# Split-precision float32r matmuls for two stages of the spectral mixer, with reworked inverse-H tables, buffers and handshakes

A Trainium2 kernel in raw Bass, reviewed for correctness before it was run.

## The reference

~~~python
import numpy as np
import jax
import jax.numpy as jnp
def _softmax(x, axis=-1):
    return jax.nn.softmax(x, axis=axis)
def _gelu(x):
    return jax.nn.gelu(x, approximate=True)
def _silu(x):
    return jax.nn.silu(x)
def _sigmoid(x):
    return jax.nn.sigmoid(x)
def _layernorm(x, axis=-1, eps=1e-5):
    m = jnp.mean(x, axis=axis, keepdims=True)
    v = jnp.var(x, axis=axis, keepdims=True)
    return (x - m) / jnp.sqrt(v + eps)
def _scatter_add(tgt, idx, src, axis=0):
    return tgt.at[idx].add(src)
def _segment_sum(src, seg, n):
    return jax.ops.segment_sum(src, seg, n)
kernel_name = 'mk_conv_seq_d1_conv_nhwc768_a02469'
def setup_inputs(seed: int = 0):
    np.random.seed(seed)
    _w = jnp.asarray
    def _rec_inputs():
        import jax
        import jax.numpy as jnp
        _gk = jax.random.key(seed)
        x = -4.65e-05 + 0.9999 * jax.random.normal(jax.random.fold_in(_gk, 1), (4, 128, 128, 768), jnp.float32)
        return x
    x = _rec_inputs()
    def _L0_conv_setup():
        import jax, jax.numpy as jnp
        import numpy as np
        NUM_HEADS = 8
        HIDDEN_SIZE = 768
        BLOCK = HIDDEN_SIZE // NUM_HEADS
        FACTOR = 1
        LAMBDA = 0.01
        FRACTION = 1.0
        SCALE = 0.02
        def softshrink(x, lambd):
            return jnp.where(x > lambd, x - lambd, jnp.where(x < -lambd, x + lambd, jnp.zeros_like(x)))
        key = jax.random.key(seed)
        k = jax.random.split(key, 5)
        B, H, W = (4, 128, 128)
        x = jax.random.normal(k[0], (B, H, W, HIDDEN_SIZE), dtype=jnp.float32)
        w1 = SCALE * jax.random.normal(k[1], (2, NUM_HEADS, BLOCK, BLOCK * FACTOR), dtype=jnp.float32)
        b1 = SCALE * jax.random.normal(k[2], (2, NUM_HEADS, BLOCK * FACTOR), dtype=jnp.float32)
        w2 = SCALE * jax.random.normal(k[3], (2, NUM_HEADS, BLOCK * FACTOR, BLOCK), dtype=jnp.float32)
        b2 = SCALE * jax.random.normal(k[4], (2, NUM_HEADS, BLOCK), dtype=jnp.float32)
        return {'x': x, 'w1': w1, 'b1': b1, 'w2': w2, 'b2': b2}
    _L0_conv_all = _L0_conv_setup()
    _L0_conv_in = {k: v for k, v in _L0_conv_all.items() if k in ('w1', 'b1', 'w2', 'b2', )}
    del _L0_conv_all
    return {
        "x": x,
        "L0_conv_w1": _L0_conv_in["w1"],
        "L0_conv_b1": _L0_conv_in["b1"],
        "L0_conv_w2": _L0_conv_in["w2"],
        "L0_conv_b2": _L0_conv_in["b2"],
    }
def reference(x, L0_conv_w1, L0_conv_b1, L0_conv_w2, L0_conv_b2):
    import jax
    import jax.numpy as jnp
    def _L0_conv_ref(x, w1, b1, w2, b2):
        import jax, jax.numpy as jnp
        import numpy as np
        NUM_HEADS = 8
        HIDDEN_SIZE = 768
        BLOCK = HIDDEN_SIZE // NUM_HEADS
        FACTOR = 1
        LAMBDA = 0.01
        FRACTION = 1.0
        SCALE = 0.02
        def softshrink(x, lambd):
            return jnp.where(x > lambd, x - lambd, jnp.where(x < -lambd, x + lambd, jnp.zeros_like(x)))
        bias = x
        dtype = x.dtype
        xf32 = x.astype(jnp.float32)
        B, H, W, C = x.shape
        xs = jnp.fft.rfft2(xf32, axes=(1, 2))
        Wm = W // 2 + 1
        xs = xs.reshape(B, H, Wm, NUM_HEADS, BLOCK)
        total_modes = H // 2 + 1
        kept = int(total_modes * FRACTION)
        lo, hi = (total_modes - kept, min(total_modes + kept, H))
        wk = min(kept, Wm)
        xr = jnp.real(xs[:, lo:hi, :wk])
        xi = jnp.imag(xs[:, lo:hi, :wk])
        o1r = jax.nn.relu(jnp.einsum('bxyhi,hio->bxyho', xr, w1[0]) - jnp.einsum('bxyhi,hio->bxyho', xi, w1[1]) + b1[0])
        o1i = jax.nn.relu(jnp.einsum('bxyhi,hio->bxyho', xi, w1[0]) + jnp.einsum('bxyhi,hio->bxyho', xr, w1[1]) + b1[1])
        o2r = jnp.einsum('bxyho,hoi->bxyhi', o1r, w2[0]) - jnp.einsum('bxyho,hoi->bxyhi', o1i, w2[1]) + b2[0]
        o2i = jnp.einsum('bxyho,hoi->bxyhi', o1i, w2[0]) + jnp.einsum('bxyho,hoi->bxyhi', o1r, w2[1]) + b2[1]
        zr = jnp.zeros((B, H, Wm, NUM_HEADS, BLOCK), dtype=jnp.float32).at[:, lo:hi, :wk].set(o2r)
        zi = jnp.zeros((B, H, Wm, NUM_HEADS, BLOCK), dtype=jnp.float32).at[:, lo:hi, :wk].set(o2i)
        out_c = softshrink(zr, LAMBDA) + 1j * softshrink(zi, LAMBDA)
        out_c = out_c.reshape(B, H, Wm, C)
        out = jnp.fft.irfft2(out_c, s=(H, W), axes=(1, 2))
        return out.astype(dtype) + bias
    def _gn(v, G=32, eps=1e-5):
        B_, H_, W_, C_ = v.shape
        g = v.reshape(B_, H_, W_, G, C_ // G)
        m = jnp.mean(g, axis=(1, 2, 4), keepdims=True)
        s = jnp.var(g, axis=(1, 2, 4), keepdims=True)
        return ((g - m) / jnp.sqrt(s + eps)).reshape(v.shape)
    def _ln_c(v, eps=1e-6):
        m = jnp.mean(v, axis=-1, keepdims=True)
        s = jnp.var(v, axis=-1, keepdims=True)
        return (v - m) / jnp.sqrt(s + eps)
    def _ln_t(v, eps=1e-5):
        m = jnp.mean(v, axis=-1, keepdims=True)
        s = jnp.var(v, axis=-1, keepdims=True)
        return (v - m) / jnp.sqrt(s + eps)
    def _to_tokens(v):
        B_, H_, W_, C_ = v.shape
        return v.reshape(B_, H_ * W_, C_)
    def _from_tokens(t, like):
        return t.reshape(like.shape)
    x = _L0_conv_ref(x, L0_conv_w1, L0_conv_b1, L0_conv_w2, L0_conv_b2)
    return x
_drawn_inputs = setup_inputs
def setup_inputs(seed=0):
    import zlib
    import numpy as np
    out = dict(_drawn_inputs(seed))
    spreads = {}
    factors = {'L0_conv_b1': 200.0, 'L0_conv_b2': 200.0}
    for name, (base, spread) in spreads.items():
        noise = np.random.default_rng([zlib.crc32(name.encode()), seed]).standard_normal(out[name].shape)
        drawn = base * np.exp(spread * noise) if base else spread * noise
        out[name] = jnp.asarray(drawn.astype(out[name].dtype))
    for name, factor in factors.items():
        out[name] = (out[name] * factor).astype(out[name].dtype)
    return out
~~~

## The kernel before

This version passed the check below.

~~~python
import concourse.bass as bass
from concourse import mybir
from contextlib import ExitStack
def fourier_mixer_kernel(nc, x, w1, b1, w2, b2, f_w, f_h, g_h, g_w, mirror, turn, out):
    F32 = mybir.dt.float32
    ALU = mybir.AluOpType
    ACT = mybir.ActivationFunctionType
    IMAGES, H, W, CHANNELS = x.shape
    HEADS, C = w1.shape[1], w1.shape[2]
    P = 128
    assert H == W == P
    HALF = P // 2
    LAMBDA = 0.01
    NCOS, NSIN = HALF + 1, HALF - 1
    GC = 4
    GROUPS = C // GC
    A_BANKS = 4
    CK = 4
    CHUNKS = [[0, HALF]] + [list(range(k, min(k + CK, HALF))) for k in range(1, HALF, CK)]
    NCH = len(CHUNKS)
    DK = 2
    MERGED = 1
    BANKS_OF = [[(0, 0, DK)]]
    for ks in CHUNKS[1:]:
        BANKS_OF.append([(1 + sum(map(len, BANKS_OF)) + i, k, min(DK, len(ks) - k))
                         for i, k in enumerate(range(0, len(ks), DK))])
    NB = 1 + sum(map(len, BANKS_OF))
    assert NB % 2 == 0
    LOADS = 4
    HL = H // LOADS
    PAIRS = HEADS // 2
    with ExitStack() as ctx:
        def sb(name, shape, dt=F32):
            return ctx.enter_context(nc.sbuf_tensor(name, shape, dt))
        def sem(name):
            return ctx.enter_context(nc.semaphore(name))
        tile = [sb(f"tile{s}", [P, H, C]) for s in range(2)]
        spec = sb("spec", [P, P + HALF, C])
        real_z = sb("real_z", [P, 2, 2, C])
        xr = [sb(f"xr{i}", [C, CK, P]) for i in range(2)]
        xi = [sb(f"xi{i}", [C, CK, P]) for i in range(2)]
        o_r = [sb(f"o_r{i}", [C + 1, CK, P]) for i in range(2)]
        o_i = [sb(f"o_i{i}", [C, CK, P]) for i in range(2)]
        above = [sb(f"above{i}", [P, 2, DK * C]) for i in range(2)]
        u = [sb(f"u{i}", [P, GC, H]) for i in range(2)]
        w1t = [sb(f"w1t{s}", [C, 3, C]) for s in range(2)]
        w2a = [sb(f"w2a{s}", [C + 1, 2, C]) for s in range(2)]
        w2b = [sb(f"w2b{s}", [C, 2, C]) for s in range(2)]
        b1t = [sb(f"b1t{s}", [C, 2]) for s in range(2)]
        fw = sb("fw", [P, P])
        fh = sb("fh", [P, P])
        gh = sb("gh", [P, P])
        gw = sb("gw", [P, P])
        mir = sb("mir", [P, 3, P])
        sgn = sb("sgn", [P, 2])
        low = sb("low", [P, 1])
        minus = sb("minus", [C, C])
        started = sb("started", [P, 1])
        ones = sb("ones", [P, DK + 1, C])
        bank = [ctx.enter_context(nc.psum_tensor(f"bank{i}", [P, 512], F32)) for i in range(8)]
        b_bank = bank[0:4]
        c_bank = bank[4:6]
        d_bank = bank[6:8]
        consts_in = sem("consts_in")
        set_once = sem("set_once")
        x_loaded = [sem(f"x_loaded{s}") for s in range(2)]
        x_stored = [sem(f"x_stored{s}") for s in range(2)]
        w_loaded = [sem(f"w_loaded{s}") for s in range(2)]
        w_ready = [sem(f"w_ready{s}") for s in range(2)]
        a_done = sem("a_done")
        y_ready = sem("y_ready")
        b_done = sem("b_done")
        b_copied = sem("b_copied")
        x_ready = sem("x_ready")
        c_done = sem("c_done")
        o_ready = sem("o_ready")
        d_done = sem("d_done")
        above_ready = sem("above_ready")
        z_ready = sem("z_ready")
        z_doubled = sem("z_doubled")
        e_done = sem("e_done")
        e_copied = sem("e_copied")
        u_ready = sem("u_ready")
        f_done = sem("f_done")
        added = sem("added")
        x_v = x.rearrange("b h w (g s c) -> b g s w h c", s=2, c=C)
        out_v = out.rearrange("b h w (g s c) -> b g s w h c", s=2, c=C)
        w1_v = w1.rearrange("r (g s) i o -> g s i r o", s=2)
        b1_v = b1.rearrange("r (g s) o -> g s o r", s=2)
        w2_v = w2.rearrange("r (g s) i o -> g s r i o", s=2)
        b2_v = b2.rearrange("r (g s) (a o) -> g s a r o", s=2, a=1)
        W_DMAS = 6
        block = ctx.enter_context(nc.Block())
        @block.sync
        def _(sp):
            for dst, src in ((fw, f_w), (fh, f_h), (gh, g_h), (gw, g_w), (mir, mirror), (sgn, turn)):
                sp.dma_start(dst[:], src).then_inc(consts_in, 16)
            with sp.Fori(0, IMAGES) as b:
                with sp.Fori(0, PAIRS) as g:
                    t = b * PAIRS + g
                    for s in range(2):
                        sp.wait_ge(x_stored[s], t * (16 * LOADS) + 1)
                        for q in range(LOADS):
                            sp.dma_start(tile[s][:, q * HL:(q + 1) * HL, :],
                                         x_v[b, g, s, :, q * HL:(q + 1) * HL, :]).then_inc(x_loaded[s], 16)
                        sp.dma_start(w1t[s][:, 0:2, :], w1_v[g, s]).then_inc(w_loaded[s], 16)
                        sp.dma_start(b1t[s][:], b1_v[g, s], allow_slow_non_contiguous=True).then_inc(w_loaded[s], 16)
                        for r in range(2):
                            sp.dma_start(w2a[s][0:C, r, :], w2_v[g, s, r]).then_inc(w_loaded[s], 16)
                        sp.dma_start(w2b[s][:, 1, :], w2_v[g, s, 0]).then_inc(w_loaded[s], 16)
                        sp.dma_start(w2a[s][C:C + 1, :, :], b2_v[g, s]).then_inc(w_loaded[s], 16)
        @block.gpsimd
        def _(pool):
            nc.gpsimd.memset(low[:], -LAMBDA)
            nc.gpsimd.memset(minus[:], -1.0)
            nc.gpsimd.memset(ones[:], 1.0).then_inc(set_once, 1)
            pool.wait_ge(set_once, 1)
            with pool.Fori(0, IMAGES * PAIRS) as t:
                for s in range(2):
                    pool.wait_ge(w_loaded[s], (t + 1) * (16 * W_DMAS))
                    nc.gpsimd.tensor_tensor(w1t[s][:, 2, :], w1t[s][:, 1, :], minus[:], ALU.mult)
                    nc.gpsimd.tensor_tensor(w2b[s][:, 0, :], w2a[s][0:C, 1, :], minus[:],
                                            ALU.mult).then_inc(w_ready[s], 1)
                    for k in range(1, NCH):
                        for j, k0, m in BANKS_OF[k]:
                            ky = CHUNKS[k][k0]
                            if j == MERGED + 1:
                                ky, m = 0, m + 1
                            pool.wait_ge(z_ready, (t * 2 + s) * NB + (j + 1))
                            real = spec[:, ky:ky + m, :]
                            last = nc.gpsimd.tensor_tensor(spec[:, P + ky:P + ky + m, :], real,
                                                           ones[:, 0:m, :], ALU.mult)
                    last.then_inc(z_doubled, 1)
        @block.tensor
        def _(pe):
            def stage_a(n, s):
                for g in range(GROUPS):
                    if g >= A_BANKS:
                        pe.wait_ge(y_ready, n * GROUPS + (g - A_BANKS + 1))
                    for c in range(GC):
                        last = nc.tensor.matmul(b_bank[g % A_BANKS][:, c * P:(c + 1) * P],
                                                tile[s][:, :, g * GC + c], fw[:], start=True, stop=True)
                    last.then_inc(a_done, 1)
            def stage_b(n, s, k):
                if k == 0:
                    pe.wait_ge(y_ready, (n + 1) * GROUPS)
                if k >= 2:
                    pe.wait_ge(x_ready, n * NCH + (k - 1))
                re, im = b_bank[2 * (k % 2)], b_bank[2 * (k % 2) + 1]
                for i, ky in enumerate(CHUNKS[k]):
                    last = nc.tensor.matmul(re[0:C, i * P:(i + 1) * P], spec[:, ky, :], fh[:],
                                            start=True, stop=True)
                    if k:
                        last = nc.tensor.matmul(im[0:C, i * P:(i + 1) * P], spec[:, HALF + ky, :], fh[:],
                                                start=True, stop=True)
                last.then_inc(b_done, 1)
            def stage_c(n, s, k):
                pe.wait_ge(x_ready, n * NCH + (k + 1))
                if k:
                    pe.wait_ge(o_ready, n * NCH + k)
                m = len(CHUNKS[k])
                r, i = xr[k % 2][:, 0:m, :], xi[k % 2][:, 0:m, :]
                W1 = w1t[s]
                for o, (a, b) in zip(c_bank, (((0, r), (2, i)), ((0, i), (1, r)))):
                    nc.tensor.matmul(o[0:C, 0:m * P], W1[:, a[0], :], a[1], start=True, stop=False)
                    last = nc.tensor.matmul(o[0:C, 0:m * P], W1[:, b[0], :], b[1], start=False, stop=True)
                last.then_inc(c_done, 1)
            def stage_d(n, s, k):
                pe.wait_ge(o_ready, n * NCH + (k + 1))
                for j, k0, m in BANKS_OF[k]:
                    if j >= 2:
                        pe.wait_ge(z_ready, n * NB + (j - 1))
                    else:
                        pe.wait_ge(added, n * GROUPS + 1)
                    o = d_bank[j % 2][:, 0:2 * m * C].rearrange("p (r k c) -> p k r c", r=2, c=C)
                    for i in range(m):
                        nc.tensor.matmul(o[:, i], o_r[k % 2][:, k0 + i, :], w2a[s][:], start=True, stop=False)
                        last = nc.tensor.matmul(o[:, i], o_i[k % 2][:, k0 + i, :], w2b[s][:],
                                                start=False, stop=True)
                    last.then_inc(d_done, 1)
            def merge_real(n):
                pe.wait_ge(z_ready, n * NB + 1)
                o = d_bank[MERGED % 2]
                pe.wait_ge(added, n * GROUPS + 1)
                even, odd, minus_odd = mir[:, 0, :], mir[:, 1, :], mir[:, 2, :]
                nc.tensor.matmul(o[:, 0:C], even, real_z[:, 0, 0, :], start=True, stop=False)
                nc.tensor.matmul(o[:, 0:C], minus_odd, real_z[:, 1, 1, :], start=False, stop=True)
                nc.tensor.matmul(o[:, C:2 * C], even, real_z[:, 0, 1, :], start=True, stop=False)
                nc.tensor.matmul(o[:, C:2 * C], odd, real_z[:, 1, 0, :], start=False,
                                 stop=True).then_inc(d_done, 1)
            def stage_e(n, g):
                if g == 0:
                    pe.wait_ge(z_ready, (n + 1) * NB)
                    pe.wait_ge(z_doubled, n + 1)
                if g >= 2:
                    pe.wait_ge(u_ready, n * GROUPS + (g - 1))
                o = c_bank[g % 2][:, :].rearrange("p (c h) -> p c h", c=GC)
                for c in range(GC):
                    nc.tensor.matmul(o[:, c, 0:NCOS], spec[:, 0:P, g * GC + c], gh[:, 0:NCOS],
                                     start=True, stop=True)
                    last = nc.tensor.matmul(o[:, c, NCOS:P], spec[:, HALF:, g * GC + c], gh[:, NCOS:P],
                                            start=True, stop=True)
                last.then_inc(e_done, 1)
            def stage_f(n, g):
                pe.wait_ge(u_ready, n * GROUPS + (g + 1))
                if g >= 2:
                    pe.wait_ge(added, n * GROUPS + g)
                nc.tensor.matmul(d_bank[g % 2][:, :], gw[:], u[g % 2][:], start=True,
                                 stop=True).then_inc(f_done, 1)
            pe.wait_ge(consts_in, 16 * 6)
            pe.wait_ge(added, 1)
            with pe.Fori(0, IMAGES * PAIRS) as t:
                for s in range(2):
                    n = t * 2 + s
                    pe.wait_ge(x_loaded[s], (t + 1) * (16 * LOADS))
                    stage_a(n, s)
                    pe.wait_ge(w_ready[s], t + 1)
                    for k in range(-2, NCH):
                        if k + 2 < NCH:
                            stage_b(n, s, k + 2)
                        if 0 <= k + 1 < NCH:
                            stage_c(n, s, k + 1)
                        if k == 1:
                            merge_real(n)
                        if k >= 0:
                            stage_d(n, s, k)
                    for g in range(-2, GROUPS):
                        if g >= 0:
                            stage_f(n, g)
                        if g + 2 < GROUPS:
                            stage_e(n, g + 2)
        @block.scalar
        def _(act):
            def copy_y(n, g):
                act.wait_ge(a_done, n * GROUPS + (g + 1))
                nc.scalar.activation(spec[:, 0:P, g * GC:(g + 1) * GC].rearrange("p k c -> p c k"),
                                     b_bank[g % A_BANKS][:, :].rearrange("p (c k) -> p c k", c=GC),
                                     ACT.Copy).then_inc(y_ready, 1)
            def copy_b(n, k):
                act.wait_ge(b_done, n * NCH + (k + 1))
                m = len(CHUNKS[k])
                r, i = xr[k % 2][:, 0:m, :], xi[k % 2][:, 0:m, :]
                re, im = (b_bank[2 * (k % 2) + j][0:C, 0:m * P].rearrange("c (k m) -> c k m", k=m)
                          for j in range(2))
                nc.scalar.activation(r[:, :, 0:NCOS], re[:, :, 0:NCOS], ACT.Copy)
                if k:
                    nc.scalar.activation(i[:, :, 0:NCOS], im[:, :, 0:NCOS], ACT.Copy).then_inc(b_copied, 1)
                else:
                    nc.scalar.activation(r[:, :, NCOS:P], re[:, :, 1:HALF], ACT.Copy)
                    nc.scalar.activation(i[:, :, NCOS:P], re[:, :, NCOS:P], ACT.Copy).then_inc(b_copied, 1)
            def relu(n, s, k):
                act.wait_ge(c_done, n * NCH + (k + 1))
                m = len(CHUNKS[k])
                for j, o in enumerate((o_r, o_i)):
                    last = nc.scalar.activation(o[k % 2][0:C, 0:m, :], c_bank[j][0:C, 0:m * P], ACT.Relu,
                                                bias=b1t[s][:, j:j + 1])
                last.then_inc(o_ready, 1)
            def shrink_above(n, k):
                for j, _, m in BANKS_OF[k]:
                    act.wait_ge(d_done, n * NB + (j + 1))
                    nc.scalar.activation(above[j % 2][:, :, 0:m * C], d_bank[j % 2][:, 0:2 * m * C], ACT.Relu,
                                         bias=low[:]).then_inc(above_ready, 1)
            def copy_e(n, g):
                act.wait_ge(e_done, n * GROUPS + (g + 1))
                if g >= 2:
                    act.wait_ge(f_done, n * GROUPS + (g - 1))
                nc.scalar.activation(u[g % 2][:, :, 0:NCOS],
                                     c_bank[g % 2][:, :].rearrange("p (c h) -> p c h", c=GC)[:, :, 0:NCOS],
                                     ACT.Copy).then_inc(e_copied, 1)
            act.wait_ge(set_once, 1)
            with act.Fori(0, IMAGES) as b:
                with act.Fori(0, PAIRS) as p:
                    t = b * PAIRS + p
                    for s in range(2):
                        n = t * 2 + s
                        for g in range(GROUPS):
                            copy_y(n, g)
                        act.wait_ge(w_loaded[s], (t + 1) * (16 * W_DMAS))
                        for k in range(-2, NCH):
                            if k + 2 < NCH:
                                copy_b(n, k + 2)
                            if 0 <= k + 1 < NCH:
                                relu(n, s, k + 1)
                            if k >= 0:
                                shrink_above(n, k)
                        for g in range(GROUPS):
                            copy_e(n, g)
                        act.wait_ge(added, (n + 1) * GROUPS + 1)
                        for q in range(LOADS):
                            act.dma_start(out_v[b, p, s, :, q * HL:(q + 1) * HL, :],
                                          tile[s][:, q * HL:(q + 1) * HL, :]).then_inc(x_stored[s], 16)
            for s in range(2):
                act.wait_ge(x_stored[s], 16 * LOADS * IMAGES * PAIRS + 1)
        @block.vector
        def _(dve):
            def combine_b(n, k):
                dve.wait_ge(b_copied, n * NCH + (k + 1))
                m = len(CHUNKS[k])
                r, i = xr[k % 2][:, 0:m, :], xi[k % 2][:, 0:m, :]
                re, im = (b_bank[2 * (k % 2) + j][0:C, 0:m * P].rearrange("c (k m) -> c k m", k=m)
                          for j in range(2))
                plus, minus, sin = slice(1, HALF), slice(NCOS, P), slice(NCOS, P)
                if k == 0:
                    nc.vector.memset(i[:, :, 0:NCOS:HALF], 0.0)
                    nc.vector.tensor_scalar(i[:, :, plus], re[:, :, sin], -1.0, None,
                                            ALU.mult).then_inc(x_ready, 1)
                    return
                nc.vector.tensor_tensor(r[:, :, minus], r[:, :, plus], im[:, :, sin], ALU.subtract)
                nc.vector.tensor_tensor(i[:, :, minus], i[:, :, plus], re[:, :, sin], ALU.add)
                nc.vector.tensor_tensor(r[:, :, plus], r[:, :, plus], im[:, :, sin], ALU.add)
                nc.vector.tensor_tensor(i[:, :, plus], i[:, :, plus], re[:, :, sin],
                                        ALU.subtract).then_inc(x_ready, 1)
            def shrink(n, k):
                for i, (j, k0, m) in enumerate(BANKS_OF[k]):
                    dve.wait_ge(above_ready, n * (NB - 1) + (j + 1 if j == 0 else j))
                    if k == 0:
                        dst = real_z[:, :, :, :].rearrange("p r k c -> p r (k c)")
                    else:
                        ky = CHUNKS[k][k0]
                        dst = spec[:, 0:P, :].rearrange("p (r k) c -> p r (k c)", r=2)[:, :, ky * C:(ky + m) * C]
                    nc.vector.scalar_tensor_tensor(
                        dst, d_bank[j % 2][:, 0:2 * m * C].rearrange("p (r c) -> p r c", r=2), LAMBDA,
                        above[j % 2][:, :, 0:m * C], ALU.add, ALU.min).then_inc(z_ready, 1)
            def copy_merged(n):
                dve.wait_ge(d_done, n * NB + (MERGED + 1))
                nc.vector.tensor_copy(spec[:, 0:P:HALF, :],
                                      d_bank[MERGED % 2][:, 0:2 * C].rearrange("p (r c) -> p r c", r=2)
                                      ).then_inc(z_ready, 1)
            def combine_e(n, g):
                dve.wait_ge(e_copied, n * GROUPS + (g + 1))
                o = u[g % 2]
                sin = c_bank[g % 2][:, :].rearrange("p (c h) -> p c h", c=GC)[:, :, NCOS:P]
                nc.vector.scalar_tensor_tensor(o[:, :, P - 1:HALF:-1], sin, sgn[:, 1:2], o[:, :, 1:HALF],
                                               ALU.mult, ALU.add)
                nc.vector.scalar_tensor_tensor(o[:, :, 1:HALF], sin, sgn[:, 0:1], o[:, :, 1:HALF],
                                               ALU.mult, ALU.add).then_inc(u_ready, 1)
            def add_x(n, s, g):
                dve.wait_ge(f_done, n * GROUPS + (g + 1))
                dst = tile[s][:, :, g * GC:(g + 1) * GC].rearrange("p h c -> p c h")
                nc.vector.tensor_tensor(dst, dst, d_bank[g % 2][:, :].rearrange("p (c h) -> p c h", c=GC),
                                        ALU.add).then_inc(added, 1)
            for i in range(2):
                nc.vector.memset(o_r[i][C:C + 1, :, :], 1.0).then_inc(x_stored[i], 1)
            nc.vector.memset(started[:], 0.0).then_inc(added, 1)
            dve.wait_ge(consts_in, 16 * 6)
            with dve.Fori(0, IMAGES * PAIRS) as t:
                for s in range(2):
                    n = t * 2 + s
                    for k in range(-2, NCH):
                        if k + 2 < NCH:
                            combine_b(n, k + 2)
                        if k == 1:
                            copy_merged(n)
                        if k >= 0:
                            shrink(n, k)
                    for g in range(-2, GROUPS):
                        if g >= 0:
                            add_x(n, s, g)
                        if g + 2 < GROUPS:
                            combine_e(n, g + 2)
_INS = ["x", "L0_conv_w1", "L0_conv_b1", "L0_conv_w2", "L0_conv_b2"]
def _tables(p):
    import numpy as np
    half = p // 2
    angle = 2 * np.pi * (np.outer(np.arange(p), np.arange(half + 1)) % p) / p
    cos, sin = np.cos(angle), np.sin(angle)
    kx = np.concatenate([np.arange(half + 1), -np.arange(1, half)])
    f_w = np.concatenate([cos[:, :half + 1], -sin[:, 1:half]], 1)
    f_h = np.concatenate([cos, sin[:, 1:half]], 1)
    back = 2 * np.pi * (np.outer(kx, np.arange(half + 1)) % p) / p
    g_h = np.concatenate([np.cos(back), np.sin(back)[:, 1:half]], 1)
    g_w = 2 * f_w.T / p ** 2
    g_w[0] /= 2
    g_w[half] /= 2
    partner = np.array([list(kx % p).index((-k) % p) for k in kx])
    same, swap = np.eye(p), np.eye(p)[partner]
    even, odd = (same + swap) / 2, (same - swap) / 2
    mirror = np.stack([even, odd.T, -odd.T], 1)
    turn = np.ones((p, 2))
    turn[:half, 0] = -1
    turn[half:, 1] = -1
    return {k: np.ascontiguousarray(v, np.float32) for k, v in
            dict(f_w=f_w, f_h=f_h, g_h=g_h, g_w=g_w, mirror=mirror, turn=turn).items()}
def kernel(**inputs):
    import numpy as _np
    import concourse.bacc as _bacc
    from concourse import mybir as _mybir
    from concourse.bass_utils import run_bass_kernel_spmd as _run
    nc = _bacc.Bacc("TRN2", target_bir_lowering=False, num_devices=1)
    arrays, args = {}, []
    for name in _INS:
        arrays[f"in_{name}_dram"] = _np.ascontiguousarray(inputs[name])
    for name, a in _tables(128).items():
        arrays[f"const_{name}_dram"] = a
    for name, a in arrays.items():
        args.append(nc.dram_tensor(name, a.shape, _mybir.dt.from_np(a.dtype), kind="ExternalInput").ap())
    shape = inputs["x"].shape
    args.append(nc.dram_tensor("out_0_dram", shape, _mybir.dt.float32, kind="ExternalOutput").ap())
    fourier_mixer_kernel(nc, *args)
    r = _run(nc, [arrays], core_ids=[0])
    return r.results[0]["out_0_dram"]
~~~

## The change

The change replaces the slow fp32 matmuls of the first head layer (stage C) and the inverse W transform (stage F) with three float32r products each: each operand is split into a rounded `high` part and a `rest` part. The inverse H transform now accumulates a full cosine and a full minus-sine table in PSUM, so the half-range fold on the Vector engine disappears. The scratch for the shrink moves into its destination. Several weight and spectrum buffers become single, and `gw` borrows `real_z` before the loop, so that the split operands fit in SBUF.

~~~diff
--- before.py
+++ after.py
@@ -1,9 +1,9 @@
 import concourse.bass as bass
 from concourse import mybir
 from contextlib import ExitStack
-def fourier_mixer_kernel(nc, x, w1, b1, w2, b2, f_w, f_h, g_h, g_w, mirror, turn, out):
-    F32 = mybir.dt.float32
+def fourier_mixer_kernel(nc, x, w1, b1, w2, b2, f_w, f_h, g_h, g_w, mirror, out):
+    F32, F32R = mybir.dt.float32, mybir.dt.float32r
     ALU = mybir.AluOpType
     ACT = mybir.ActivationFunctionType
     IMAGES, H, W, CHANNELS = x.shape
     HEADS, C = w1.shape[1], w1.shape[2]
@@ -36,51 +36,58 @@
             return ctx.enter_context(nc.semaphore(name))
         tile = [sb(f"tile{s}", [P, H, C]) for s in range(2)]
         spec = sb("spec", [P, P + HALF, C])
         real_z = sb("real_z", [P, 2, 2, C])
-        xr = [sb(f"xr{i}", [C, CK, P]) for i in range(2)]
-        xi = [sb(f"xi{i}", [C, CK, P]) for i in range(2)]
+        xs = sb("xs", [C, 2, CK, P])
+        high = [sb(f"high{i}", [P, 2, CK * P], F32R) for i in range(2)]
+        rest = [sb(f"rest{i}", [P, 2, CK * P], F32R) for i in range(2)]
         o_r = [sb(f"o_r{i}", [C + 1, CK, P]) for i in range(2)]
         o_i = [sb(f"o_i{i}", [C, CK, P]) for i in range(2)]
-        above = [sb(f"above{i}", [P, 2, DK * C]) for i in range(2)]
-        u = [sb(f"u{i}", [P, GC, H]) for i in range(2)]
-        w1t = [sb(f"w1t{s}", [C, 3, C]) for s in range(2)]
-        w2a = [sb(f"w2a{s}", [C + 1, 2, C]) for s in range(2)]
-        w2b = [sb(f"w2b{s}", [C, 2, C]) for s in range(2)]
+        w1t = sb("w1t", [C, 2, C])
+        w1_high = sb("w1_high", [C, 3, C], F32R)
+        w1_rest = sb("w1_rest", [C, 3, C], F32R)
+        w2t = [sb(f"w2t{s}", [C + 1, 3, C]) for s in range(2)]
         b1t = [sb(f"b1t{s}", [C, 2]) for s in range(2)]
         fw = sb("fw", [P, P])
         fh = sb("fh", [P, P])
-        gh = sb("gh", [P, P])
-        gw = sb("gw", [P, P])
+        gh = sb("gh", [P, 2, P])
+        gw = real_z[:, 0, :, :].rearrange("p k c -> p (k c)")[:, 0:P]
+        gw_high = sb("gw_high", [P, P], F32R)
+        gw_rest = sb("gw_rest", [P, P], F32R)
         mir = sb("mir", [P, 3, P])
-        sgn = sb("sgn", [P, 2])
         low = sb("low", [P, 1])
-        minus = sb("minus", [C, C])
+        minus = sb("minus", [P, 1, C])
         started = sb("started", [P, 1])
-        ones = sb("ones", [P, DK + 1, C])
-        bank = [ctx.enter_context(nc.psum_tensor(f"bank{i}", [P, 512], F32)) for i in range(8)]
-        b_bank = bank[0:4]
-        c_bank = bank[4:6]
-        d_bank = bank[6:8]
+        psum = ctx.enter_context(nc.psum_tensor("banks", [P, 8, 512], F32))
+        b_bank = [psum[:, i, :] for i in range(4)]
+        c_bank = [psum[:, 4 + i, :] for i in range(2)]
+        d_bank = [psum[:, 6 + i, :] for i in range(2)]
         consts_in = sem("consts_in")
         set_once = sem("set_once")
         x_loaded = [sem(f"x_loaded{s}") for s in range(2)]
         x_stored = [sem(f"x_stored{s}") for s in range(2)]
-        w_loaded = [sem(f"w_loaded{s}") for s in range(2)]
-        w_ready = [sem(f"w_ready{s}") for s in range(2)]
+        w1_loaded = sem("w1_loaded")
+        w2_loaded = [sem(f"w2_loaded{s}") for s in range(2)]
+        w_signed = sem("w_signed")
+        w_high = sem("w_high")
+        w_ready = sem("w_ready")
+        g_high = sem("g_high")
+        g_ready = sem("g_ready")
         a_done = sem("a_done")
         y_ready = sem("y_ready")
         b_done = sem("b_done")
         b_copied = sem("b_copied")
+        combined = sem("combined")
+        x_high = sem("x_high")
         x_ready = sem("x_ready")
         c_done = sem("c_done")
         o_ready = sem("o_ready")
         d_done = sem("d_done")
         above_ready = sem("above_ready")
         z_ready = sem("z_ready")
         z_doubled = sem("z_doubled")
         e_done = sem("e_done")
-        e_copied = sem("e_copied")
+        u_high = sem("u_high")
         u_ready = sem("u_ready")
         f_done = sem("f_done")
         added = sem("added")
         x_v = x.rearrange("b h w (g s c) -> b g s w h c", s=2, c=C)
@@ -88,49 +95,56 @@
         w1_v = w1.rearrange("r (g s) i o -> g s i r o", s=2)
         b1_v = b1.rearrange("r (g s) o -> g s o r", s=2)
         w2_v = w2.rearrange("r (g s) i o -> g s r i o", s=2)
         b2_v = b2.rearrange("r (g s) (a o) -> g s a r o", s=2, a=1)
-        W_DMAS = 6
+        W2_DMAS = 4
+        def parts(j, m):
+            return d_bank[j % 2][:, 0:2 * m * C].rearrange("p (r c) -> p r c", r=2)
+        def z_place(k, k0, m):
+            if k == 0:
+                return real_z[:, :, :, :].rearrange("p r k c -> p r (k c)")
+            ky = CHUNKS[k][k0]
+            return spec[:, 0:P, :].rearrange("p (r k) c -> p r (k c)", r=2)[:, :, ky * C:(ky + m) * C]
         block = ctx.enter_context(nc.Block())
         @block.sync
         def _(sp):
-            for dst, src in ((fw, f_w), (fh, f_h), (gh, g_h), (gw, g_w), (mir, mirror), (sgn, turn)):
-                sp.dma_start(dst[:], src).then_inc(consts_in, 16)
+            for dst, src in ((fw[:], f_w), (fh[:], f_h), (gh[:], g_h), (gw, g_w), (mir[:], mirror)):
+                sp.dma_start(dst, src).then_inc(consts_in, 16)
             with sp.Fori(0, IMAGES) as b:
                 with sp.Fori(0, PAIRS) as g:
                     t = b * PAIRS + g
                     for s in range(2):
+                        n = t * 2 + s
                         sp.wait_ge(x_stored[s], t * (16 * LOADS) + 1)
                         for q in range(LOADS):
                             sp.dma_start(tile[s][:, q * HL:(q + 1) * HL, :],
                                          x_v[b, g, s, :, q * HL:(q + 1) * HL, :]).then_inc(x_loaded[s], 16)
-                        sp.dma_start(w1t[s][:, 0:2, :], w1_v[g, s]).then_inc(w_loaded[s], 16)
-                        sp.dma_start(b1t[s][:], b1_v[g, s], allow_slow_non_contiguous=True).then_inc(w_loaded[s], 16)
+                        sp.dma_start(b1t[s][:], b1_v[g, s],
+                                     allow_slow_non_contiguous=True).then_inc(w2_loaded[s], 16)
                         for r in range(2):
-                            sp.dma_start(w2a[s][0:C, r, :], w2_v[g, s, r]).then_inc(w_loaded[s], 16)
-                        sp.dma_start(w2b[s][:, 1, :], w2_v[g, s, 0]).then_inc(w_loaded[s], 16)
-                        sp.dma_start(w2a[s][C:C + 1, :, :], b2_v[g, s]).then_inc(w_loaded[s], 16)
+                            sp.dma_start(w2t[s][0:C, 1 + r, :], w2_v[g, s, r]).then_inc(w2_loaded[s], 16)
+                        sp.dma_start(w2t[s][C:C + 1, 1:3, :], b2_v[g, s]).then_inc(w2_loaded[s], 16)
+                        sp.wait_ge(w_ready, n + 1)
+                        sp.dma_start(w1t[:, 0:2, :], w1_v[g, s]).then_inc(w1_loaded, 16)
         @block.gpsimd
         def _(pool):
             nc.gpsimd.memset(low[:], -LAMBDA)
-            nc.gpsimd.memset(minus[:], -1.0)
-            nc.gpsimd.memset(ones[:], 1.0).then_inc(set_once, 1)
+            nc.gpsimd.memset(minus[:], -1.0).then_inc(set_once, 1)
             pool.wait_ge(set_once, 1)
             with pool.Fori(0, IMAGES * PAIRS) as t:
                 for s in range(2):
-                    pool.wait_ge(w_loaded[s], (t + 1) * (16 * W_DMAS))
-                    nc.gpsimd.tensor_tensor(w1t[s][:, 2, :], w1t[s][:, 1, :], minus[:], ALU.mult)
-                    nc.gpsimd.tensor_tensor(w2b[s][:, 0, :], w2a[s][0:C, 1, :], minus[:],
-                                            ALU.mult).then_inc(w_ready[s], 1)
+                    n = t * 2 + s
+                    pool.wait_ge(w2_loaded[s], (t + 1) * (16 * W2_DMAS))
+                    nc.gpsimd.tensor_tensor(w2t[s][0:C, 0, :], w2t[s][0:C, 2, :], minus[0:C, 0, :],
+                                            ALU.mult).then_inc(w_signed, 1)
                     for k in range(1, NCH):
                         for j, k0, m in BANKS_OF[k]:
                             ky = CHUNKS[k][k0]
                             if j == MERGED + 1:
                                 ky, m = 0, m + 1
-                            pool.wait_ge(z_ready, (t * 2 + s) * NB + (j + 1))
-                            real = spec[:, ky:ky + m, :]
-                            last = nc.gpsimd.tensor_tensor(spec[:, P + ky:P + ky + m, :], real,
-                                                           ones[:, 0:m, :], ALU.mult)
+                            pool.wait_ge(z_ready, n * NB + (j + 1))
+                            last = nc.gpsimd.tensor_tensor(spec[:, P + ky:P + ky + m, :], spec[:, ky:ky + m, :],
+                                                           minus[:].broadcast_to([P, m, C]), ALU.mult)
                     last.then_inc(z_doubled, 1)
         @block.tensor
         def _(pe):
             def stage_a(n, s):
@@ -158,13 +172,14 @@
                 pe.wait_ge(x_ready, n * NCH + (k + 1))
                 if k:
                     pe.wait_ge(o_ready, n * NCH + k)
                 m = len(CHUNKS[k])
-                r, i = xr[k % 2][:, 0:m, :], xi[k % 2][:, 0:m, :]
-                W1 = w1t[s]
-                for o, (a, b) in zip(c_bank, (((0, r), (2, i)), ((0, i), (1, r)))):
-                    nc.tensor.matmul(o[0:C, 0:m * P], W1[:, a[0], :], a[1], start=True, stop=False)
-                    last = nc.tensor.matmul(o[0:C, 0:m * P], W1[:, b[0], :], b[1], start=False, stop=True)
+                hi, lo = high[k % 2][0:C, :, 0:m * P], rest[k % 2][0:C, :, 0:m * P]
+                for o, mats in zip(c_bank, ((0, 2), (1, 0))):
+                    terms = [(w, v[:, part, :]) for part, j in enumerate(mats) for w, v in
+                             ((w1_high[:, j, :], hi), (w1_high[:, j, :], lo), (w1_rest[:, j, :], hi))]
+                    for q, (w, v) in enumerate(terms):
+                        last = nc.tensor.matmul(o[0:C, 0:m * P], w, v, start=q == 0, stop=q == len(terms) - 1)
                 last.then_inc(c_done, 1)
             def stage_d(n, s, k):
                 pe.wait_ge(o_ready, n * NCH + (k + 1))
                 for j, k0, m in BANKS_OF[k]:
@@ -173,10 +188,10 @@
                     else:
                         pe.wait_ge(added, n * GROUPS + 1)
                     o = d_bank[j % 2][:, 0:2 * m * C].rearrange("p (r k c) -> p k r c", r=2, c=C)
                     for i in range(m):
-                        nc.tensor.matmul(o[:, i], o_r[k % 2][:, k0 + i, :], w2a[s][:], start=True, stop=False)
-                        last = nc.tensor.matmul(o[:, i], o_i[k % 2][:, k0 + i, :], w2b[s][:],
+                        nc.tensor.matmul(o[:, i], o_r[k % 2][:, k0 + i, :], w2t[s][:, 1:3, :], start=True, stop=False)
+                        last = nc.tensor.matmul(o[:, i], o_i[k % 2][:, k0 + i, :], w2t[s][0:C, 0:2, :],
                                                 start=False, stop=True)
                     last.then_inc(d_done, 1)
             def merge_real(n):
                 pe.wait_ge(z_ready, n * NB + 1)
@@ -195,27 +210,31 @@
                 if g >= 2:
                     pe.wait_ge(u_ready, n * GROUPS + (g - 1))
                 o = c_bank[g % 2][:, :].rearrange("p (c h) -> p c h", c=GC)
                 for c in range(GC):
-                    nc.tensor.matmul(o[:, c, 0:NCOS], spec[:, 0:P, g * GC + c], gh[:, 0:NCOS],
-                                     start=True, stop=True)
-                    last = nc.tensor.matmul(o[:, c, NCOS:P], spec[:, HALF:, g * GC + c], gh[:, NCOS:P],
-                                            start=True, stop=True)
+                    nc.tensor.matmul(o[:, c, :], spec[:, 0:P, g * GC + c], gh[:, 0, :], start=True, stop=False)
+                    last = nc.tensor.matmul(o[:, c, :], spec[:, HALF:, g * GC + c], gh[:, 1, :],
+                                            start=False, stop=True)
                 last.then_inc(e_done, 1)
             def stage_f(n, g):
                 pe.wait_ge(u_ready, n * GROUPS + (g + 1))
                 if g >= 2:
                     pe.wait_ge(added, n * GROUPS + g)
-                nc.tensor.matmul(d_bank[g % 2][:, :], gw[:], u[g % 2][:], start=True,
+                hi, lo = high[g % 2][:, 0, :], rest[g % 2][:, 0, :]
+                nc.tensor.matmul(d_bank[g % 2][:, :], gw_high[:], hi, start=True, stop=False)
+                nc.tensor.matmul(d_bank[g % 2][:, :], gw_high[:], lo, start=False, stop=False)
+                nc.tensor.matmul(d_bank[g % 2][:, :], gw_rest[:], hi, start=False,
                                  stop=True).then_inc(f_done, 1)
-            pe.wait_ge(consts_in, 16 * 6)
+            pe.wait_ge(consts_in, 16 * 5)
+            pe.wait_ge(g_ready, 1)
             pe.wait_ge(added, 1)
             with pe.Fori(0, IMAGES * PAIRS) as t:
                 for s in range(2):
                     n = t * 2 + s
                     pe.wait_ge(x_loaded[s], (t + 1) * (16 * LOADS))
                     stage_a(n, s)
-                    pe.wait_ge(w_ready[s], t + 1)
+                    pe.wait_ge(w_ready, n + 2)
+                    pe.wait_ge(w_signed, n + 1)
                     for k in range(-2, NCH):
                         if k + 2 < NCH:
                             stage_b(n, s, k + 2)
                         if 0 <= k + 1 < NCH:
@@ -238,127 +257,147 @@
                                      ACT.Copy).then_inc(y_ready, 1)
             def copy_b(n, k):
                 act.wait_ge(b_done, n * NCH + (k + 1))
                 m = len(CHUNKS[k])
-                r, i = xr[k % 2][:, 0:m, :], xi[k % 2][:, 0:m, :]
-                re, im = (b_bank[2 * (k % 2) + j][0:C, 0:m * P].rearrange("c (k m) -> c k m", k=m)
-                          for j in range(2))
-                nc.scalar.activation(r[:, :, 0:NCOS], re[:, :, 0:NCOS], ACT.Copy)
+                sums = psum[0:C, 2 * (k % 2):2 * (k % 2) + 2, 0:m * P].rearrange("c r (k m) -> c r k m", k=m)
                 if k:
-                    nc.scalar.activation(i[:, :, 0:NCOS], im[:, :, 0:NCOS], ACT.Copy).then_inc(b_copied, 1)
+                    act.wait_ge(x_ready, n * NCH + k)
+                    nc.scalar.activation(xs[:, :, 0:m, 0:NCOS], sums[:, :, :, 0:NCOS],
+                                         ACT.Copy).then_inc(b_copied, 1)
                 else:
-                    nc.scalar.activation(r[:, :, NCOS:P], re[:, :, 1:HALF], ACT.Copy)
-                    nc.scalar.activation(i[:, :, NCOS:P], re[:, :, NCOS:P], ACT.Copy).then_inc(b_copied, 1)
+                    nc.scalar.activation(xs[:, 0, 0:m, 0:NCOS], sums[:, 0, :, 0:NCOS], ACT.Copy)
+                    nc.scalar.activation(xs[:, 0, 0:m, NCOS:P], sums[:, 0, :, 1:HALF], ACT.Copy)
+                    nc.scalar.activation(xs[:, 1, 0:m, NCOS:P], sums[:, 0, :, NCOS:P],
+                                         ACT.Copy).then_inc(b_copied, 1)
+            def split_x(n, k):
+                act.wait_ge(combined, n * NCH + (k + 1))
+                m = len(CHUNKS[k])
+                nc.scalar.activation(high[k % 2][0:C, :, 0:m * P],
+                                     xs[:, :, 0:m, :].rearrange("c r k m -> c r (k m)"),
+                                     ACT.Copy).then_inc(x_high, 1)
             def relu(n, s, k):
                 act.wait_ge(c_done, n * NCH + (k + 1))
                 m = len(CHUNKS[k])
                 for j, o in enumerate((o_r, o_i)):
                     last = nc.scalar.activation(o[k % 2][0:C, 0:m, :], c_bank[j][0:C, 0:m * P], ACT.Relu,
                                                 bias=b1t[s][:, j:j + 1])
                 last.then_inc(o_ready, 1)
             def shrink_above(n, k):
-                for j, _, m in BANKS_OF[k]:
+                for j, k0, m in BANKS_OF[k]:
                     act.wait_ge(d_done, n * NB + (j + 1))
-                    nc.scalar.activation(above[j % 2][:, :, 0:m * C], d_bank[j % 2][:, 0:2 * m * C], ACT.Relu,
+                    nc.scalar.activation(z_place(k, k0, m), parts(j, m), ACT.Relu,
                                          bias=low[:]).then_inc(above_ready, 1)
-            def copy_e(n, g):
+            def split_u(n, g):
                 act.wait_ge(e_done, n * GROUPS + (g + 1))
                 if g >= 2:
                     act.wait_ge(f_done, n * GROUPS + (g - 1))
-                nc.scalar.activation(u[g % 2][:, :, 0:NCOS],
-                                     c_bank[g % 2][:, :].rearrange("p (c h) -> p c h", c=GC)[:, :, 0:NCOS],
-                                     ACT.Copy).then_inc(e_copied, 1)
+                nc.scalar.activation(high[g % 2][:, 0, :], c_bank[g % 2], ACT.Copy).then_inc(u_high, 1)
             act.wait_ge(set_once, 1)
             with act.Fori(0, IMAGES) as b:
                 with act.Fori(0, PAIRS) as p:
                     t = b * PAIRS + p
                     for s in range(2):
                         n = t * 2 + s
                         for g in range(GROUPS):
                             copy_y(n, g)
-                        act.wait_ge(w_loaded[s], (t + 1) * (16 * W_DMAS))
+                        act.wait_ge(w2_loaded[s], (t + 1) * (16 * W2_DMAS))
                         for k in range(-2, NCH):
                             if k + 2 < NCH:
                                 copy_b(n, k + 2)
                             if 0 <= k + 1 < NCH:
                                 relu(n, s, k + 1)
+                            if k + 2 < NCH:
+                                split_x(n, k + 2)
                             if k >= 0:
                                 shrink_above(n, k)
                         for g in range(GROUPS):
-                            copy_e(n, g)
+                            split_u(n, g)
                         act.wait_ge(added, (n + 1) * GROUPS + 1)
                         for q in range(LOADS):
                             act.dma_start(out_v[b, p, s, :, q * HL:(q + 1) * HL, :],
                                           tile[s][:, q * HL:(q + 1) * HL, :]).then_inc(x_stored[s], 16)
             for s in range(2):
                 act.wait_ge(x_stored[s], 16 * LOADS * IMAGES * PAIRS + 1)
         @block.vector
         def _(dve):
+            def split_w(n):
+                dve.wait_ge(w1_loaded, (n + 1) * 16)
+                nc.vector.tensor_copy(w1_high[:, 0:2, :], w1t[:])
+                nc.vector.tensor_scalar(w1_high[:, 2, :], w1t[:, 1, :], -1.0, None, ALU.mult).then_inc(w_high, 1)
+                dve.wait_ge(w_high, n + 1)
+                nc.vector.tensor_tensor(w1_rest[:, 0:2, :], w1t[:], w1_high[:, 0:2, :].bitcast(F32), ALU.subtract)
+                nc.vector.scalar_tensor_tensor(w1_rest[:, 2, :], w1t[:, 1, :], -1.0,
+                                               w1_high[:, 2, :].bitcast(F32), ALU.mult,
+                                               ALU.subtract).then_inc(w_ready, 1)
             def combine_b(n, k):
                 dve.wait_ge(b_copied, n * NCH + (k + 1))
                 m = len(CHUNKS[k])
-                r, i = xr[k % 2][:, 0:m, :], xi[k % 2][:, 0:m, :]
+                r, i = xs[:, 0, 0:m, :], xs[:, 1, 0:m, :]
                 re, im = (b_bank[2 * (k % 2) + j][0:C, 0:m * P].rearrange("c (k m) -> c k m", k=m)
                           for j in range(2))
-                plus, minus, sin = slice(1, HALF), slice(NCOS, P), slice(NCOS, P)
+                plus, minus_, sin = slice(1, HALF), slice(NCOS, P), slice(NCOS, P)
                 if k == 0:
                     nc.vector.memset(i[:, :, 0:NCOS:HALF], 0.0)
                     nc.vector.tensor_scalar(i[:, :, plus], re[:, :, sin], -1.0, None,
-                                            ALU.mult).then_inc(x_ready, 1)
+                                            ALU.mult).then_inc(combined, 1)
                     return
-                nc.vector.tensor_tensor(r[:, :, minus], r[:, :, plus], im[:, :, sin], ALU.subtract)
-                nc.vector.tensor_tensor(i[:, :, minus], i[:, :, plus], re[:, :, sin], ALU.add)
+                nc.vector.tensor_tensor(r[:, :, minus_], r[:, :, plus], im[:, :, sin], ALU.subtract)
+                nc.vector.tensor_tensor(i[:, :, minus_], i[:, :, plus], re[:, :, sin], ALU.add)
                 nc.vector.tensor_tensor(r[:, :, plus], r[:, :, plus], im[:, :, sin], ALU.add)
                 nc.vector.tensor_tensor(i[:, :, plus], i[:, :, plus], re[:, :, sin],
+                                        ALU.subtract).then_inc(combined, 1)
+            def rest_x(n, k):
+                dve.wait_ge(x_high, n * NCH + (k + 1))
+                m = len(CHUNKS[k])
+                nc.vector.tensor_tensor(rest[k % 2][0:C, :, 0:m * P],
+                                        xs[:, :, 0:m, :].rearrange("c r k m -> c r (k m)"),
+                                        high[k % 2][0:C, :, 0:m * P].bitcast(F32),
                                         ALU.subtract).then_inc(x_ready, 1)
             def shrink(n, k):
-                for i, (j, k0, m) in enumerate(BANKS_OF[k]):
+                for j, k0, m in BANKS_OF[k]:
                     dve.wait_ge(above_ready, n * (NB - 1) + (j + 1 if j == 0 else j))
-                    if k == 0:
-                        dst = real_z[:, :, :, :].rearrange("p r k c -> p r (k c)")
-                    else:
-                        ky = CHUNKS[k][k0]
-                        dst = spec[:, 0:P, :].rearrange("p (r k) c -> p r (k c)", r=2)[:, :, ky * C:(ky + m) * C]
-                    nc.vector.scalar_tensor_tensor(
-                        dst, d_bank[j % 2][:, 0:2 * m * C].rearrange("p (r c) -> p r c", r=2), LAMBDA,
-                        above[j % 2][:, :, 0:m * C], ALU.add, ALU.min).then_inc(z_ready, 1)
+                    dst = z_place(k, k0, m)
+                    nc.vector.scalar_tensor_tensor(dst, parts(j, m), LAMBDA, dst, ALU.add,
+                                                   ALU.min).then_inc(z_ready, 1)
             def copy_merged(n):
                 dve.wait_ge(d_done, n * NB + (MERGED + 1))
                 nc.vector.tensor_copy(spec[:, 0:P:HALF, :],
                                       d_bank[MERGED % 2][:, 0:2 * C].rearrange("p (r c) -> p r c", r=2)
                                       ).then_inc(z_ready, 1)
-            def combine_e(n, g):
-                dve.wait_ge(e_copied, n * GROUPS + (g + 1))
-                o = u[g % 2]
-                sin = c_bank[g % 2][:, :].rearrange("p (c h) -> p c h", c=GC)[:, :, NCOS:P]
-                nc.vector.scalar_tensor_tensor(o[:, :, P - 1:HALF:-1], sin, sgn[:, 1:2], o[:, :, 1:HALF],
-                                               ALU.mult, ALU.add)
-                nc.vector.scalar_tensor_tensor(o[:, :, 1:HALF], sin, sgn[:, 0:1], o[:, :, 1:HALF],
-                                               ALU.mult, ALU.add).then_inc(u_ready, 1)
+            def rest_u(n, g):
+                dve.wait_ge(u_high, n * GROUPS + (g + 1))
+                nc.vector.tensor_tensor(rest[g % 2][:, 0, :], c_bank[g % 2], high[g % 2][:, 0, :].bitcast(F32),
+                                        ALU.subtract).then_inc(u_ready, 1)
             def add_x(n, s, g):
                 dve.wait_ge(f_done, n * GROUPS + (g + 1))
                 dst = tile[s][:, :, g * GC:(g + 1) * GC].rearrange("p h c -> p c h")
-                nc.vector.tensor_tensor(dst, dst, d_bank[g % 2][:, :].rearrange("p (c h) -> p c h", c=GC),
+                nc.vector.tensor_tensor(dst, dst, d_bank[g % 2].rearrange("p (c h) -> p c h", c=GC),
                                         ALU.add).then_inc(added, 1)
             for i in range(2):
                 nc.vector.memset(o_r[i][C:C + 1, :, :], 1.0).then_inc(x_stored[i], 1)
             nc.vector.memset(started[:], 0.0).then_inc(added, 1)
-            dve.wait_ge(consts_in, 16 * 6)
+            nc.vector.memset(started[:], 0.0).then_inc(w_ready, 1)
+            dve.wait_ge(consts_in, 16 * 5)
+            nc.vector.tensor_copy(gw_high[:], gw).then_inc(g_high, 1)
+            dve.wait_ge(g_high, 1)
+            nc.vector.tensor_tensor(gw_rest[:], gw, gw_high[:].bitcast(F32), ALU.subtract).then_inc(g_ready, 1)
             with dve.Fori(0, IMAGES * PAIRS) as t:
                 for s in range(2):
                     n = t * 2 + s
+                    split_w(n)
                     for k in range(-2, NCH):
                         if k + 2 < NCH:
                             combine_b(n, k + 2)
+                            rest_x(n, k + 2)
                         if k == 1:
                             copy_merged(n)
                         if k >= 0:
                             shrink(n, k)
                     for g in range(-2, GROUPS):
                         if g >= 0:
                             add_x(n, s, g)
                         if g + 2 < GROUPS:
-                            combine_e(n, g + 2)
+                            rest_u(n, g + 2)
 _INS = ["x", "L0_conv_w1", "L0_conv_b1", "L0_conv_w2", "L0_conv_b2"]
 def _tables(p):
     import numpy as np
     half = p // 2
@@ -366,22 +405,19 @@
     cos, sin = np.cos(angle), np.sin(angle)
     kx = np.concatenate([np.arange(half + 1), -np.arange(1, half)])
     f_w = np.concatenate([cos[:, :half + 1], -sin[:, 1:half]], 1)
     f_h = np.concatenate([cos, sin[:, 1:half]], 1)
-    back = 2 * np.pi * (np.outer(kx, np.arange(half + 1)) % p) / p
-    g_h = np.concatenate([np.cos(back), np.sin(back)[:, 1:half]], 1)
+    to_h = 2 * np.pi * (np.outer(kx, np.arange(p)) % p) / p
+    g_h = np.stack([np.cos(to_h), -np.sin(to_h)], 1)
     g_w = 2 * f_w.T / p ** 2
     g_w[0] /= 2
     g_w[half] /= 2
     partner = np.array([list(kx % p).index((-k) % p) for k in kx])
     same, swap = np.eye(p), np.eye(p)[partner]
     even, odd = (same + swap) / 2, (same - swap) / 2
     mirror = np.stack([even, odd.T, -odd.T], 1)
-    turn = np.ones((p, 2))
-    turn[:half, 0] = -1
-    turn[half:, 1] = -1
     return {k: np.ascontiguousarray(v, np.float32) for k, v in
-            dict(f_w=f_w, f_h=f_h, g_h=g_h, g_w=g_w, mirror=mirror, turn=turn).items()}
+            dict(f_w=f_w, f_h=f_h, g_h=g_h, g_w=g_w, mirror=mirror).items()}
 def kernel(**inputs):
     import numpy as _np
     import concourse.bacc as _bacc
     from concourse import mybir as _mybir
~~~

## The check

The check is the build for the chip, then a run in the instruction-level simulator with its race detector on. The run must end, and the outputs must be finite and agree with the reference within bounds. The ways it can end:

A. it passes
B. a data race: two accesses to the same memory (SBUF, PSUM or DRAM) that nothing orders, a PSUM bank conflict among them
C. a semaphore race: a wait that different increments can meet, or an increment or clear that is not ordered with a wait and can change what the wait sees
D. deadlock or hang: instructions wait on each other for ever, whether the build finds the cycle, the simulator stops, or the run times out
E. NaN or inf turns up in an output or on the way
F. wrong values: finite, but they differ from the reference by more than the check allows
G. a read of memory that was never written or still holds another tile's data, or an access out of bounds
H. the build refuses the kernel: no space, an operand or instruction that the hardware rules do not allow, or a check of the builder such as low-precision accumulation
I. the chip stops the program with an error

## The review, before the run

**Space (least trusted).** Bytes per partition:
- `tile` 98304, `spec` 73728, `real_z` 1536, `xs` 4096.
- `high` and `rest` 16384, `o_r` and `o_i` 8192.
- w1 tensors 3072, `w2t` 2304, tables and `mir` 4608.
- `minus` 384, and a few words for `b1t`, `low` and `started`.

The sum is about 212.6 KB against about 208 KiB, the usable size the Trainium skill's SBUF page gives. Rounding small tensors up to 32 bytes gives 212736. It fits, but only just. The alias `gw = real_z[...]` saves 512 bytes and looks sized to this limit.

**The alias.** The Vector engine reads `gw` into `gw_high` and `gw_rest`, then raises `g_ready`. PE waits `g_ready` before any matmul. ACT first writes `real_z` after `d_done`. Ordered.

**`xs`, now single.** `copy_b(k)` waits `x_ready >= n*NCH + k`, so `rest_x(k-1)` has finished reading. For k = 0, ACT already passed `relu(n-1, 16)`, whose `c_done` follows the last `x_ready`. ACT's read in `split_x` follows `combined`, and `rest_x` follows `x_high`. No same-engine read-after-write is left bare.

**`high`/`rest`.** `split_x(k)` comes after `relu(k-1)`, hence after `c_done` of chunks k-1 and k-2, so the slot `k % 2` is free. `rest_x(k)` inherits that through `x_high`. In stage F, `split_u(g)` waits `f_done` of g-2, and `rest_u` inherits it. Between units, ACT waits `added` first.

**w1.** There is one `w1t` and one `w1_loaded`. SP waits `w_ready >= n+1`. The count starts at 1 from the second `started` memset, and `split_w(n)` makes it n+2, which is the value PE waits for. Only one w1 DMA is ever in flight. `w1_high` is rewritten after `add_x(n-1, 23)`, whose `f_done` follows all of stage C. `w_high` orders the same-engine read.

**w2.** Four DMAs match `W2_DMAS = 4`. Slot 0 is minus w2[1], so `w2t[0:C, 0:2]` and `w2t[:, 1:3]` equal the old `w2b` and `w2a`. `w_signed` counts one per unit.

**In-place shrink.** ACT writes relu(z-λ) into `z_place` after `d_done`. PE has then read those `spec` columns in stage B. The Vector engine then takes min(z+λ, dst) after `above_ready`, which counts 33 = NB-1 per unit. GpSimd reads only after `z_ready`.

**Progress.** In trip k:
- PE runs B(k+2), C(k+1), D(k).
- ACT runs copy_b(k+2), relu(k+1), split_x(k+2), shrink_above(k).
- The Vector engine runs combine_b(k+2), rest_x(k+2), shrink(k).

C(k+1) needs `rest_x(k+1)`, which belongs to trip k-1. `relu(k+1)` needs only C(k+1), so no cycle forms. At k = 1, `merge_real` needs `shrink(0)` from trip 0, and D's bank j = 3 needs `copy_merged`, which waits only on `merge_real`. SP's wait for `split_w(n-1)` depends on a w1 load already issued.

**PSUM.** `x_ready` now follows both bank readers, so B(k+2) is safe. In stage E each 128-column group closes before the next `start=True`. The PSUM page says `first_mm` clears bits, not data, so finished columns survive. ACT and Vector reads of `c_bank[g % 2]` are ordered by `u_high`. The two-bank read in `copy_b` covers only its own pair.

**Algebra.** Columns 128..191 hold minus the real part, so column 64+ky gives zi·cos + zr·sin, and column ky gives zr·cos − zi·sin. The merged columns 0 and 64 keep only the even and odd projections they need. `mats` (0,2) and (1,0) match the reference signs. Pool writes ky 0..63 in full, so stage E reads no unwritten column.

**Numerics and rules.** Every float32r matmul has float32r tensors on both sides, all written as float32r. Only the low×low product is dropped, far below any plausible bound. Free sizes are 256, 384 or 512, each within one bank. In the loop, all Vector operands start at partition 0.

A 81%, B 3%, C 1%, D 2%, E 1%, F 3%, G 1%, H 7%, I 1%.

Forecast: A

## The result

The version failed with a data race.

~~~text
RaceCondition: Single-core race (core 0)
WRITE(started) without proper synchronization with prior op WRITE(started) which is DVE instruction #3, but this WRITE is only synchronized with DVE instructions through #0.
Prior Instruction I-3860 : DVE Memset out=[dt.float32@started_set:[[1, 128], [1, 1]]] mode=Const constant=0  update:S[added]++1
Current Instruction I-3861 : DVE Memset out=[dt.float32@started_set:[[1, 128], [1, 1]]] mode=Const constant=0  update:S[w_ready]++1
~~~

## The repair

A later version passed the same check. Against the failing version:

~~~diff
--- before.py
+++ after.py
@@ -56,7 +56,7 @@
         mir = sb("mir", [P, 3, P])
         low = sb("low", [P, 1])
         minus = sb("minus", [P, 1, C])
-        started = sb("started", [P, 1])
+        started = sb("started", [P, 2])
         psum = ctx.enter_context(nc.psum_tensor("banks", [P, 8, 512], F32))
         b_bank = [psum[:, i, :] for i in range(4)]
         c_bank = [psum[:, 4 + i, :] for i in range(2)]
@@ -374,8 +374,8 @@
                                         ALU.add).then_inc(added, 1)
             for i in range(2):
                 nc.vector.memset(o_r[i][C:C + 1, :, :], 1.0).then_inc(x_stored[i], 1)
-            nc.vector.memset(started[:], 0.0).then_inc(added, 1)
-            nc.vector.memset(started[:], 0.0).then_inc(w_ready, 1)
+            nc.vector.memset(started[:, 0:1], 0.0).then_inc(added, 1)
+            nc.vector.memset(started[:, 1:2], 0.0).then_inc(w_ready, 1)
             dve.wait_ge(consts_in, 16 * 5)
             nc.vector.tensor_copy(gw_high[:], gw).then_inc(g_high, 1)
             dve.wait_ge(g_high, 1)
~~~

## Which parts matter

Each of these was run through the same check:

- only the part of the repair at lines 59 to 59 (from `started = sb("started", [P, 1])`) of the failing version: failed with a data race, as before
- only the part of the repair at lines 377 to 378 (from `nc.vector.memset(started[:], 0.0).then_inc(added, 1)`) of the failing version: was refused by the build ("IndexError: slice (Some(1), Some(2), None) for dimension 1 is out of range [0, 1] for [128, 1] /   line 435, in kernel: fourier_mixer_kernel(nc, *args) /   line 320, in fourier_mixer_kernel: @block.vector")

## Why

The fault lies in two adjacent lines of the Vector engine's prologue:

`nc.vector.memset(started[:], 0.0).then_inc(added, 1)`
`nc.vector.memset(started[:], 0.0).then_inc(w_ready, 1)`

Both write all of `started`, which was allocated as `started = sb("started", [P, 1])`. The first line was already in the passing version. The change added the second, so that `w_ready` starts at 1 and SP's `sp.wait_ge(w_ready, n + 1)` can pass for the first w1 load. The new line reused the same scratch tensor as a carrier for a second increment.

No wait stands between the two lines, or before them in the Vector engine's program. The first wait there is `dve.wait_ge(consts_in, 16 * 5)`, which comes after both.

The tool's numbers fit. Counting from 1, the memsets of `o_r[0]` and `o_r[1]` are Vector instructions 1 and 2, and the first `started` memset is number 3. The message names "DVE instruction #3" as the prior write. It says the current one "is only synchronized with DVE instructions through #0", so the engine had waited on none of its own completions. Program order on the Vector engine did not count as synchronization between these two writes of the same bytes. (Accumulating matmuls on PE, as in `stage_f`, write the same PSUM bytes with no wait between them, and the repaired version passed with them.) The printed pair agrees: I-3860 updates `added`, I-3861 updates `w_ready`, and both have the output pattern `[[1, 128], [1, 1]]`.

The two `o_r[i]` memsets and the first two writes in `split_w` escape because they do not write the same bytes twice. The two `o_r[i]` memsets go to different tensors. In `split_w`, the copy writes `w1_high[:, 0:2, :]` and the next line writes `w1_high[:, 2, :]`. In `combine_b`, a later line overwrites `r[:, :, plus]` that an earlier line on the same engine only read. That write-after-read passed in the version before and in the repaired one.

The repair widens the tensor to `[P, 2]` and gives each memset its own column, `started[:, 0:1]` and `started[:, 1:2]`. The writes are then disjoint, and each still raises its own semaphore once. The runs of parts divide the work:
- Line 59 alone leaves both memsets writing `started[:]`, and the race remains.
- Lines 377 to 378 alone are refused with an IndexError, because column 1 does not exist.

So the column split removes the overlap, and the wider allocation only makes it possible. Both are needed.

This is a real cure: the two memsets no longer write the same bytes, so no ordering between them is needed. Nothing reads `started`, so the result does not depend on it either way.

The rest of the change is not involved. The float32r splits, the in-place shrink, the single `xs`, the `gw` alias and the new tables are identical in the repaired version, which passed.

A `dve.wait_ge(added, 1)` between the two memsets would also order them (not run). The repaired version passed with that form for a read-after-write, at `dve.wait_ge(g_high, 1)`; for these two writes it was not tried.

## On a chip

The code shows no harm to the output: both memsets store 0.0, nothing reads `started`, and each semaphore gets its increment whichever write lands last. Only the checker's objection is shown here; no run on a chip is shown.

## The review in hindsight

The review looked straight at the faulty line and took only its semaphore value: "The count starts at 1 from the second `started` memset". It never asked what else that memset writes. Its remark on same-engine hazards, "No same-engine read-after-write is left bare", was made about `xs` and covered one hazard kind only. Write-after-write on one engine was not examined.

The code held enough to see it. The diff adds a second memset of the whole of `started` directly below the first, and the first Vector wait comes after both. Listing every tensor with two Vector writes and no wait between them would have turned up `started` in the prologue.

The place named least trusted, space, was not at fault: the repaired version uses one more word per partition and passed. That pass contradicts none of the review's findings on the new buffers and handshakes. B received 3%.

## What to carry to other kernels

When a change adds an instruction only to raise a semaphore, check what that instruction writes as well as what it counts. Here two Vector-engine writes of the same bytes with no wait between them were a race to this checker, even though the values were equal and nothing read them. Give each signalling write its own bytes. In raw Bass, check same-engine write-after-write alongside read-after-write, in the code before the loops too.
